# A change to a kernel

A Trainium2 kernel in Tile for eight cores. Each change is traced through the code before it is run; then its result is given, and at the end why.

## The inputs

From the reference program:

~~~python
kernel_name = 'mk_seq_preln_d1_jaxref_r8_d914cf'
_drawn_inputs = setup_float32
def setup_float32(seed: int=0):
    np.random.seed(seed)
    _w = jnp.asarray
    def _L0_attn_setup():
        import jax, jax.numpy as jnp
        import numpy as np
        N_HEADS = 16
        HEAD_DIM = 64
        DIM = 128
        BATCH = 2
        SEQ = 256
        key = jax.random.key(0)
        ks = jax.random.split(key, 6)
        hd = N_HEADS * HEAD_DIM
        scale_in = 1.0 / np.sqrt(DIM)
        scale_out = 1.0 / np.sqrt(hd)
        return {'x': jax.random.normal(ks[0], (BATCH, SEQ, DIM), dtype=jnp.float32), 'Wq': jax.random.normal(ks[1], (DIM, hd), dtype=jnp.float32) * scale_in, 'Wk': jax.random.normal(ks[2], (DIM, hd), dtype=jnp.float32) * scale_in, 'Wv': jax.random.normal(ks[3], (DIM, hd), dtype=jnp.float32) * scale_in, 'Wo': jax.random.normal(ks[4], (hd, DIM), dtype=jnp.float32) * scale_out, 'bo': jnp.zeros((DIM,), dtype=jnp.float32)}
    _L0_attn_in = _L0_attn_setup()
    def _L0_ffn_setup():
        import jax, jax.numpy as jnp
        import numpy as np
        NUM_EXPERTS = 160
        TOP_K = 8
        ROUTED_SCALE = 2.5
        HIDDEN = 128
        INTER = 64
        key = jax.random.key(0)
        ks = jax.random.split(key, 7)
        B, S = (1, 256)
        return {'hidden_states': jax.random.normal(ks[0], (B, S, HIDDEN), dtype=jnp.float32), 'router_w': jax.random.normal(ks[1], (NUM_EXPERTS, HIDDEN), dtype=jnp.float32) * 0.02, 'expert_bias': jnp.zeros((NUM_EXPERTS,), dtype=jnp.float32), 'w_gate': jax.random.normal(ks[2], (NUM_EXPERTS, INTER, HIDDEN), dtype=jnp.float32) * 0.02, 'w_down': jax.random.normal(ks[3], (NUM_EXPERTS, HIDDEN, INTER), dtype=jnp.float32) * 0.02, 'w_gate_shared': jax.random.normal(ks[4], (INTER, HIDDEN), dtype=jnp.float32) * 0.02, 'w_down_shared': jax.random.normal(ks[5], (HIDDEN, INTER), dtype=jnp.float32) * 0.02}
    _L0_ffn_in = _L0_ffn_setup()
    _d = {'L0_attn_x': _L0_attn_in['x'], 'L0_attn_Wq': _L0_attn_in['Wq'], 'L0_attn_Wk': _L0_attn_in['Wk'], 'L0_attn_Wv': _L0_attn_in['Wv'], 'L0_attn_Wo': _L0_attn_in['Wo'], 'L0_attn_bo': _L0_attn_in['bo'], 'L0_ffn_router_w': _L0_ffn_in['router_w'], 'L0_ffn_expert_bias': _L0_ffn_in['expert_bias'], 'L0_ffn_w_gate': _L0_ffn_in['w_gate'], 'L0_ffn_w_down': _L0_ffn_in['w_down'], 'L0_ffn_w_gate_shared': _L0_ffn_in['w_gate_shared'], 'L0_ffn_w_down_shared': _L0_ffn_in['w_down_shared']}
    _x0 = _d['L0_attn_x']
    _d['L0_attn_x'] = jax.random.normal(jax.random.fold_in(jax.random.key(0), 1), (16, 256, 128), dtype=_x0.dtype)
    del _x0
    return _d
def setup_float32(seed=0):
    import zlib
    import numpy as np
    out = dict(_drawn_inputs(seed))
    spreads = {'L0_attn_bo': (0.0, 0.1), 'L0_ffn_expert_bias': (0.0, 0.578)}
    factors = {'L0_ffn_router_w': 3.685,
     'L0_ffn_w_gate': 3.522,
     'L0_ffn_w_down': 3.508,
     'L0_ffn_w_gate_shared': 3.117,
     'L0_ffn_w_down_shared': 3.07}
    for name, (base, spread) in spreads.items():
        noise = np.random.default_rng([zlib.crc32(name.encode()), seed]).standard_normal(out[name].shape)
        drawn = base * np.exp(spread * noise) if base else spread * noise
        out[name] = jnp.asarray(drawn.astype(out[name].dtype))
    for name, factor in factors.items():
        out[name] = (out[name] * factor).astype(out[name].dtype)
    return out
def setup_inputs():
    return {k: jnp.asarray(v).astype(jnp.bfloat16) for k, v in setup_float32(0).items()}
~~~

## The kernel

This version passes the check below.

~~~python
import re
import concourse.bass as bass
from concourse import mybir
from concourse.masks import make_identity
BF = mybir.dt.bfloat16
F32 = mybir.dt.float32
ACTF = mybir.ActivationFunctionType
ALU = mybir.AluOpType
AX = mybir.AxisListType
ORDER = """
Ln1 xT0 xTc0 Lo1 k00 q02 k00e q00 q02e k03 q00e q03 Lm1 k03e k01 A0 q03e k01e q01 E0 v11 q01e v01 xT1 A3 v01e v11e v00 E3 xTc1 A1 v00e v10
k02 E1 v10e wg1 q11 wg1e A4 k02e k10 E4 q11e q10 v21 k10e A2 q10e wg0 v21e E2 k13 B3 k13e B0 wg0e A6 Na3 Na0 A12 Nb3 E6 q13 Nb0 B2 q13e wd0
E12 B1 Na2 wd0e B4 A5 Na1 Na4 Nb1 A11 E5 Nb2 k11 Nb4 v20 T0 k11e v20e wd1 E11 T0e q12 k12 q12e A7 A13 k12e E7 B6 O0 wd1e E13 Na6 B5 X0 v31
Nb6 A9 Na5 La0 v31e v30 A14 E9 v30e B7 sw Nb5 E14 B12 Na7 swc A8 Lb0 B13 Nb7 E8 R0 A15 Na12 Na13 Rc0 B11 Nb13 E15 L0 B8 Na11 Lg0 A10 Nb12 T1
Th0 Ka0 E10 G0 Na8 T1e Pb0 B10 U0 Nb11 O1 Nb8 Kb0 G1 X1 Na10 B9 La1 B15 C0 Na9 Nb10 U1 Nb9 G2 Na15 Lb1 B14 C0e U2 R1 G3 Nb15 T2 Na14 U3 Nb14
G4 Rc1 T2e L1 S11 S10 U4 G5 Lg1 T3 Ka1 Ss0 U5 G6 T3e O2 U6 M0 G7 X2 O3 U7 La2 G8 M1 S20 Ss1 D0 Th1 X3 U8 G9 M2 D1 gt0 M3 Pb1 D2 U9 Kb1 G10
Lb2 La3 R2 C1 U10 G11 C1e Rc2 D3 M4 U11 L2 S12 Lb3 G12 Lg2 M5 D4 Ss2 U12 R3 G13 Rc3 M6 L3 S21 D5 U13 Ka2 G14 M7 Th2 D6 U14 M8 G15 D7 Pb2 M9
U15 G16 Sx0 Lg3 D8 M10 U16 G17 Sx1 M11 D9 U17 S13 Kb2 G18 M12 Th3 C2 D10 Pb3 U18 G19 M13 D11 U19 C2e G20 M14 D12 gt1 U20 G21 M15 D13 U21 S22
G22 M16 gt2 D14 U22 Ka3 G23 gs2 D15 Ss3 U23 M17 G24 D16 M18 U24 G25 M19 D17 U25 Sx2 G26 FLa D18 M20 U26 G27 M21 D19 U27 G28 M22 D20 U28 Kb3
D21 M23 G29 M24 C3 G30 U29 C3e D22 U30 D23 M25 G31 M26 G32 U31 gs1 D24 D25 gt3 U32 M27 G33 gs3 D26 U33 M28 D27 F1 G34 M29 D28 U34 M30 G35
D29 M31 U35 D30 M32 G36 gs0 G37 U36 M33 D31 D32 U37 F2 M34 G38 M35 D33 U38 D34 M36 G39 M37 D35 U39 FLb S23 D36 M38 D37 M39 D38 Sx3 D39 FLc
F3 F0
"""
ENG = dict(p.split(":") for p in """
q00e:A k00e:A q01e:D k01e:A q02e:D k02e:A q03e:D k03e:A v00e:D v01e:D v10e:D v11e:A q10e:A k10e:D q11e:D k11e:D q12e:D k12e:D q13e:D k13e:D
v20e:A v21e:D v30e:D v31e:A wg0e:A wd0e:D wg1e:D wd1e:D T0e:D C0e:D T1e:D C1e:D T2e:D C2e:D T3e:D C3e:D
""".split())
SHIFT = 40.0
MESH = ("core_a", "core_b", "hbm")
def input_shard_spec():
    return {
        "L0_attn_x": (MESH, None, None),
        "L0_ffn_w_gate": (MESH, None, None),
        "L0_ffn_w_down": (MESH, None, None),
    }
def kernel(tc, ins, outs):
    nc = tc.nc
    x_in = ins["L0_attn_x"]
    out = outs[0]
    NT, NB, H, D, E, NP = 4, 2, 16, 64, 160, 8
    groups = [list(range(8))]
    from contextlib import ExitStack
    ctx = ExitStack()
    with ctx:
        const = ctx.enter_context(tc.tile_pool(name="const", bufs=1))
        work = ctx.enter_context(tc.tile_pool(name="work", bufs=4))
        pexp = ctx.enter_context(tc.tile_pool(name="pexp", bufs=5))
        cbp = ctx.enter_context(tc.tile_pool(name="cbp", bufs=12))
        moe = ctx.enter_context(tc.tile_pool(name="moe", bufs=3))
        dram = ctx.enter_context(tc.tile_pool(name="dram", bufs=1, space=bass.MemoryType.DRAM))
        ps2 = ctx.enter_context(tc.tile_pool(name="ps2", bufs=2, space=bass.MemoryType.PSUM))
        ps1 = ctx.enter_context(tc.tile_pool(name="ps1", bufs=4, space=bass.MemoryType.PSUM))
        eps = const.tile([128, 1], F32, name="eps")
        sq = const.tile([128, 1], F32, name="sq")
        nc.vector.memset(eps[:], 1e-5)
        nc.scalar.activation(sq[:], eps[:], ACTF.Sqrt)
        x_sb = const.tile([128, NT, 128], BF, name="x_sb")
        nc.sync.dma_start(out=x_sb[:, 0:2, :].rearrange("p t d -> p (t d)"), in_=x_in[0, :, :].rearrange("(p t) d -> p (t d)", t=2))
        nc.scalar.dma_start(out=x_sb[:, 2:4, :], in_=x_in[1, :, :].rearrange("(t p) d -> p t d", t=2))
        wq = const.tile([128, 1024], BF, name="wq")
        wk = const.tile([128, 1024], BF, name="wk")
        wv = const.tile([128, 1024], BF, name="wv")
        nc.scalar.dma_start(out=wq[:], in_=ins["L0_attn_Wq"][:, :])
        nc.sync.dma_start(out=wk[:], in_=ins["L0_attn_Wk"][:, :])
        nc.scalar.dma_start(out=wv[:], in_=ins["L0_attn_Wv"][:, :])
        wg_n = const.tile([128, 10, 128], BF, name="wg_n")
        nc.sync.dma_start(out=wg_n[:], in_=ins["L0_ffn_w_gate"][:, :, :].rearrange("e i h -> (e i) h").rearrange("(p f) h -> p f h", f=10))
        wd_n = const.tile([128, 20, 64], BF, name="wd_n")
        nc.sync.dma_start(out=wd_n[:], in_=ins["L0_ffn_w_down"][:, :, :].rearrange("e h i -> h e i"))
        bo_b = const.tile([128, 128], BF, name="bo_b")
        nc.sync.dma_start(out=bo_b[:], in_=ins["L0_attn_bo"][:].partition_broadcast(128))
        rw_a = const.tile([128, 128], BF, name="rw_a")
        rw_b = const.tile([128, 128], BF, name="rw_b")
        nc.sync.dma_start(out=rw_a[:], in_=ins["L0_ffn_router_w"][0:128, :])
        nc.gpsimd.memset(rw_b[:], 0.0)
        nc.sync.dma_start(out=rw_b[0:32, :], in_=ins["L0_ffn_router_w"][128:160, :])
        wo = const.tile([128, 8, 128], BF, name="wo")
        nc.sync.dma_start(out=wo[:], in_=ins["L0_attn_Wo"][:, :].rearrange("(k p) d -> p k d", p=128))
        wgs = const.tile([128, 128], BF, name="wgs")
        wds = const.tile([128, 128], BF, name="wds")
        nc.gpsimd.memset(wgs[64:128, :], 0.0)
        nc.gpsimd.memset(wds[:, 64:128], 0.0)
        nc.sync.dma_start(out=wgs[0:64, :], in_=ins["L0_ffn_w_gate_shared"][:, :])
        nc.sync.dma_start(out=wds[:, 0:64], in_=ins["L0_ffn_w_down_shared"][:, :])
        eb_b = const.tile([128, E], BF, name="eb_b")
        nc.sync.dma_start(out=eb_b[:], in_=ins["L0_ffn_expert_bias"][:].partition_broadcast(128))
        ident = const.tile([128, 128], BF, name="ident")
        make_identity(nc, ident[:])
        mhalf = const.tile([128, NT], F32, name="mhalf")
        warm = const.tile([128, 512], BF, name="warm")
        va = [[const.tile([128, 8, 65], BF, name=f"va{t}{h}") for h in range(2)] for t in range(NT)]
        xn = const.tile([128, NT, 128], BF, name="xn")
        xnT = [const.tile([128, 256], BF, name=f"xnT{b}") for b in range(NB)]
        wmine = [const.tile([128, 10, 128], BF, name=f"wmine{h}") for h in range(2)]
        wallg = const.tile([128, 8, 1280], BF, name="wallg")
        walld = const.tile([128, 8, 1280], BF, name="walld")
        qT = [[const.tile([128, 2, 256], BF, name=f"qT{b}{h}") for h in range(4)] for b in range(NB)]
        kT = [[const.tile([128, 2, 256], BF, name=f"kT{b}{h}") for h in range(4)] for b in range(NB)]
        xb = [const.tile([128, 128], F32, name=f"xb{g}") for g in range(NT)]
        smallT = const.tile([128, 4, 128], BF, name="smallT")
        x1 = [const.tile([128, 128], F32, name=f"x1{g}") for g in range(NT)]
        gs = [const.tile([128, 1], F32, name=f"gs{g}") for g in range(NT)]
        x2T = [const.tile([128, 128], BF, name=f"x2T{g}") for g in range(NT)]
        rcs = const.tile([128, NT, H], F32, name="rcs")
        ob = [const.tile([128, 2, 128], BF, name=f"ob{b}") for b in range(NB)]
        oall = [const.tile([128, 8, 256], BF, name="oall0")] + [const.tile([64, 8, 2, 128], BF, name=f"oall{i}") for i in (1, 2)]
        cw0 = const.tile([128, 208], BF, name="cw0")
        nc.gpsimd.memset(cw0[:, 160:208], 0.0)
        cdr = [dram.tile([E, 128], BF, name=f"cdr{g}") for g in range(1, NT)]
        cbq = []
        ones = const.tile([128, 128], BF, name="ones")
        good = const.tile([128, 2], BF, name="good")
        goods = const.tile([128, 8, 2], BF, name="goods")
        flag = const.tile([1, 1], mybir.dt.int32, name="flag")
        DQ = [nc.sync]
        st = {}
        def ln_stats(src, n, root=False):
            stt = work.tile([128, n, 6], F32, name="ln_st", tag="ln_st")
            for i in range(n):
                nc.vector.bn_stats(out=stt[:, i, :], in_=src[:, i, :])
            return ln_rest(stt, n, root)
        def ln_rest(stt, n, root=False):
            mv = work.tile([128, n, 2], F32, name="ln_mv", tag="ln_mv")
            for i in range(n):
                nc.vector.bn_aggr(out=mv[:, i, :], in_=stt[:, i, :])
            if root:
                sd = work.tile([128, n], F32, name="ln_sd", tag="ln_sd")
                nc.scalar.activation(sd[:], mv[:, :, 1], ACTF.Sqrt, bias=eps[:])
                return mv, sd
            ve = work.tile([128, n], F32, name="ln_ve", tag="ln_ve")
            nc.vector.tensor_scalar_add(ve[:], mv[:, :, 1], 1e-5)
            rs = work.tile([128, n], F32, name="ln_rs", tag="ln_rs")
            nc.gpsimd.tensor_tensor(out=rs[:], in0=ve[:], in1=mhalf[:, 0:n], op=ALU.pow)
            return mv, rs
        def ln_apply(src, dst, n, mv, rs, eng=nc.vector):
            for i in range(n):
                eng.tensor_scalar(
                    out=dst[:, i, :],
                    in0=src[:, i, :],
                    scalar1=mv[:, i, 0:1],
                    scalar2=rs[:, i : i + 1],
                    op0=ALU.subtract,
                    op1=ALU.mult,
                )
        def evac(n, dst, src):
            if ENG[n] == "A":
                nc.scalar.copy(dst, src)
            else:
                nc.vector.tensor_copy(dst, src)
        def Ln(b):
            stt = st["ln1"] = work.tile([128, 2, 6], F32, name="ln_st", tag="ln_st")
            for i in range(2):
                nc.vector.bn_stats(out=stt[:, i, :], in_=x_sb[:, 2 + i, :])
        def Lo(b):
            st["ln1"] = ln_rest(st["ln1"], 2)
        def Lm(b):
            ln_apply(x_sb[:, 2:4, :], xn[:, 2:4, :], 2, *st.pop("ln1"))
        def xT(b):
            pt = st["xT", b] = ps1.tile([128, 256], BF, name="pt", tag="one")
            for i in range(2):
                nc.tensor.transpose(pt[:, i * 128 : (i + 1) * 128], xn[:, 2 * b + i, :], ident[:])
        def xTc(b):
            nc.vector.tensor_copy(xnT[b][:], st.pop(("xT", b))[:])
        def q(b, u, w=wq, key="q"):
            ps = st[key, b, u] = ps1.tile([128, 2, 256], F32, name="qk", tag="one")
            for j in range(2):
                p = 2 * u + j
                nc.tensor.matmul(ps[:, j, :], lhsT=w[:, p * 128 : (p + 1) * 128], rhs=xnT[b][:], start=True, stop=True)
        def k(b, u):
            q(b, u, wk, "k")
        def qe(b, u):
            evac(f"q{b}{u}e", qT[b][u][:], st.pop(("q", b, u))[:])
        def ke(b, u):
            evac(f"k{b}{u}e", kT[b][u][:], st.pop(("k", b, u))[:])
        def v(t, h):
            ps = st["v", t, h] = ps1.tile([128, 512], F32, name="vv", tag="one")
            tt = t % 2 * 128
            nc.tensor.matmul(ps[:], lhsT=xnT[t // 2][:, tt : tt + 128], rhs=wv[:, h * 512 : (h + 1) * 512], start=True, stop=True)
        def ve(t, h):
            evac(f"v{t}{h}e", va[t][h][:, :, 0:64], st.pop(("v", t, h))[:].rearrange("p (h d) -> p h d", d=64))
        def wg(h):
            pw = st["wg", h] = ps1.tile([128, 5, 128], BF, name="pw", tag="one")
            for i in range(5):
                nc.tensor.transpose(pw[:, i, :], wg_n[:, 5 * h + i, :], ident[:])
        def wd(h):
            pw = st["wd", h] = ps1.tile([128, 5, 128], BF, name="pw", tag="one")
            for i in range(5):
                t = 5 * h + i
                nc.tensor.transpose(pw[:, i, :], wd_n[:, 2 * t : 2 * t + 2, :].rearrange("p a i -> p (a i)"), ident[:])
        def wge(h):
            view = wmine[0][:].rearrange("p k f -> p (k f)").rearrange("p (q f) -> p f q", f=10)
            evac(f"wg{h}e", view[:, 5 * h : 5 * h + 5, :], st.pop(("wg", h))[:])
            gather("g")
        def wde(h):
            evac(f"wd{h}e", wmine[1][:, 5 * h : 5 * h + 5, :], st.pop(("wd", h))[:])
            gather("d")
        def gather(which):
            st["n", which] = st.get(("n", which), 0) + 1
            for i, (w, dst) in enumerate((("g", wallg), ("d", walld))):
                if st.get(("n", w)) == 2 and (w == "g" or st.get(("n", "g")) == 3):
                    st["n", w] = 3
                    with tc.collective(replica_groups=groups, shared_outs=[dst[:]], sems=1) as cc:
                        (recv,) = cc.sems
                        inc = cc.remote_dma_broadcast_einops(
                            dst[:], wmine[i][:].rearrange("p k f -> p (k f)"), remote_sem=recv, repeat="R p f -> S p R f"
                        )
                        cc.wait_inc(recv, inc, acquire=[dst[:]])
        def sw():
            pr = st["sw"] = ps1.tile([128, 4, 128], BF, name="pr", tag="one")
            for i, w in enumerate((rw_a, rw_b, wgs, wds)):
                nc.tensor.transpose(pr[:, i, :], w[:], ident[:])
        def swc():
            pr = st.pop("sw")
            nc.vector.tensor_copy(smallT[:], pr[:])
        def A(n):
            g, u = divmod(n, 4)
            b, it = divmod(g, 2)
            ps = st["A", n] = ps2.tile([128, 2, 512], F32, name="s_ji", tag="two")
            for pp in range(2):
                for jt in range(2):
                    for o in range(2):
                        r = slice(64 * o, 64 * o + 64)
                        c0 = (2 * pp + jt) * 128
                        nc.tensor.matmul(
                            ps[:, o, c0 : c0 + 128],
                            lhsT=kT[b][u][r, pp, jt * 128 : jt * 128 + 128],
                            rhs=qT[b][u][r, pp, it * 128 : it * 128 + 128],
                            start=True,
                            stop=True,
                        )
        def E_(n):
            e = st["E", n] = pexp.tile([128, 2, 512], BF, name="pT", tag="pT")
            nc.scalar.activation(e[:], st.pop(("A", n))[:], ACTF.Exp, scale=0.125, bias=-SHIFT)
        def B(n):
            g, u = divmod(n, 4)
            b, it = divmod(g, 2)
            e = st.pop(("E", n))
            po = st["B", n] = ps1.tile([128, 4, 65], F32, name="po", tag="one")
            for c in range(4):
                pp, o = divmod(c, 2)
                h = 4 * u + c
                for jt in range(2):
                    c0 = (2 * pp + jt) * 128
                    nc.tensor.matmul(
                        po[:, c, :],
                        lhsT=e[:, o, c0 : c0 + 128],
                        rhs=va[2 * b + jt][h // 8][:, h % 8, :],
                        start=(jt == 0),
                        stop=(jt == 1),
                    )
        def Na(n):
            g, u = divmod(n, 4)
            nc.vector.reciprocal(rcs[:, g, 4 * u : 4 * u + 4].unsqueeze(2), st["B", n][:, :, 64:65])
        def Nb(n):
            g, u = divmod(n, 4)
            if ("at", g) not in st:
                st["at", g] = work.tile([128, 1024], BF, name="a_sb", tag="a_sb", bufs=4)
            nc.vector.tensor_tensor(
                out=st["at", g][:, u * 256 : (u + 1) * 256].rearrange("p (c d) -> p c d", d=64),
                in0=st.pop(("B", n))[:, :, 0:64],
                in1=rcs[:, g, 4 * u : 4 * u + 4].unsqueeze(2).to_broadcast([128, 4, 64]),
                op=ALU.mult,
            )
        def T(g):
            pa = st["T", g] = ps1.tile([128, 8, 128], BF, name="pa", tag="one")
            at = st.pop(("at", g))
            for i in range(8):
                nc.tensor.transpose(pa[:, i, :], at[:, i * 128 : (i + 1) * 128], ident[:])
        def Te(g):
            if "xb" not in st:
                st["xb"] = True
                for i in range(NT):
                    nc.gpsimd.tensor_tensor(out=xb[i][:], in0=x_sb[:, i, :], in1=bo_b[:], op=ALU.add)
            st["aT", g] = work.tile([128, 8, 128], BF, name="aT", tag="aT")
            evac(f"T{g}e", st["aT", g][:], st.pop(("T", g))[:])
        def O(g):
            aT = st.pop(("aT", g))
            pw_ = st["O", g] = ps1.tile([128, 128], F32, name="pwo", tag="one")
            for i in range(8):
                nc.tensor.matmul(pw_[:], lhsT=aT[:, i, :], rhs=wo[:, i, :], start=(i == 0), stop=(i == 7))
        def X(g):
            nc.vector.tensor_tensor(out=x1[g][:], in0=st.pop(("O", g))[:], in1=xb[g][:], op=ALU.add)
        def La(g):
            st["ln", g] = ln_stats(x1[g][:].unsqueeze(1), 1)
        def Lb(g):
            x2 = st["x2", g] = work.tile([128, 1, 128], BF, name="x2", tag="x2")
            ln_apply(x1[g][:].unsqueeze(1), x2, 1, *st.pop(("ln", g)))
        def R(g):
            pt = st["R", g] = ps1.tile([128, 128], BF, name="pt2", tag="one")
            nc.tensor.transpose(pt[:], st.pop(("x2", g))[:, 0, :], ident[:])
        def Rc(g):
            nc.vector.tensor_copy(x2T[g][:], st.pop(("R", g))[:])
        def L(g):
            pl = st["L", g] = ps1.tile([128, E], F32, name="pl", tag="one")
            nc.tensor.matmul(pl[:], lhsT=x2T[g][:], rhs=smallT[:].rearrange("p a f -> p (a f)")[:, 0:E], start=True, stop=True)
        def Lg(g):
            lg = st["lg", g] = work.tile([128, E], F32, name="lg", tag="lg")
            nc.vector.tensor_tensor(out=lg[:], in0=st.pop(("L", g))[:], in1=eb_b[:], op=ALU.add)
        def Th(g):
            th = st["th", g] = work.tile([128, E], F32, name="th", tag="th")
            nc.scalar.activation(th[:], st["lg", g][:], ACTF.Tanh, scale=0.5)
        def Pb(g):
            pb = st["pb", g] = work.tile([128, E], F32, name="pb", tag="pb")
            nc.scalar.activation(pb[:], st.pop(("th", g))[:], ACTF.Copy, scale=0.5, bias=0.5)
        def Ka(g):
            lg = st["lg", g]
            t8 = st["t8", g] = work.tile([128, 8], F32, name="t8", tag="t8")
            nc.vector.max(out=t8[:], in_=lg[:])
            rep = st["rep", g] = work.tile([128, E], F32, name="rep", tag="rep")
            nc.vector.match_replace(out=rep[:], in_to_replace=t8[:], in_values=lg[:], imm_value=-3.0e38)
        def Kb(g):
            rep, pb = st.pop(("rep", g)), st.pop(("pb", g))
            cw = st["cw", g] = cw0 if g == 0 else work.tile([128, E], BF, name="cw", tag="cw")
            if g == 0:
                view = cw[:, 0:160].rearrange("p (k q a) -> p a q k", a=2, q=10)
            else:
                view = cw[:].rearrange("p (q a k) -> p a q k", a=2, q=10)
            for a in range(2):
                nc.vector.scalar_tensor_tensor(
                    out=view[:, a, :, :],
                    in0=rep[:].rearrange("p (q k a) -> p q k a", k=8, a=2)[:, :, :, a],
                    scalar=-2.9e38,
                    in1=pb[:].rearrange("p (q k a) -> p q k a", k=8, a=2)[:, :, :, a],
                    op0=ALU.is_lt,
                    op1=ALU.mult,
                )
        def gt(g):
            t = st["gt", g] = work.tile([128, 8], F32, name="gtt", tag="gtt")
            nc.scalar.activation(t[:], st["t8", g][:], ACTF.Tanh, scale=0.5)
        def gs_(g):
            t = st.pop(("gt", g))
            nc.vector.tensor_scalar(out=t[:], in0=t[:], scalar1=0.5, scalar2=0.5, op0=ALU.mult, op1=ALU.add)
            nc.vector.tensor_reduce(out=gs[g][:], in_=t[:], op=ALU.add, axis=AX.X)
            nc.vector.tensor_scalar(out=gs[g][:], in0=gs[g][:], scalar1=1e-9, scalar2=0.4, op0=ALU.add, op1=ALU.mult)
            nc.vector.reciprocal(gs[g][:], gs[g][:])
        def C(g):
            cw = st.pop(("cw", g))
            if g == 0:
                pc = st["C", g] = ps1.tile([68, 8, 128], BF, name="pc", tag="one")
                for i in range(8):
                    nc.tensor.transpose(pc[:, i, :], cw[:, 20 * i : 20 * i + 68], ident[:])
            else:
                pc = st["C", g] = ps1.tile([80, 2, 128], BF, name="pc", tag="one")
                for i in range(2):
                    nc.tensor.transpose(pc[:, i, :], cw[:, 80 * i : 80 * i + 80], ident[:])
        def Ce(g):
            pc = st.pop(("C", g))
            if g == 0:
                crow = work.tile([20, 8, 128], BF, name="crow", tag="crow", bufs=1)
                evac(f"C{g}e", crow[:], pc[0:20, :, :])
                st["crow", g] = crow[:].rearrange("(q a) k t -> q a (k t)", a=2)
            else:
                c80 = work.tile([80, 2, 128], BF, name="c80", tag="c80")
                evac(f"C{g}e", c80[:], pc[:])
                DQ[-1].dma_start(out=cdr[g - 1][:].rearrange("(h r) t -> r h t", h=2), in_=c80[:])
                st["crow", g] = cdr[g - 1][:].rearrange("(q a k) t -> q a (k t)", a=2, k=8)
            spread()
        def spread():
            while len(cbq) < 40 and ("crow", len(cbq) // 10) in st and len(cbq) - pos["m"] < 12:
                crow, qq = st["crow", len(cbq) // 10], len(cbq) % 10
                cbt = cbp.tile([128, 8, 128], BF, name="cbt", tag="cbt")
                src = crow[qq].unsqueeze(1).to_broadcast([2, 64, 1024])
                DQ[-1].dma_start(out=cbt[:].rearrange("p k t -> p (k t)"), in_=src)
                cbq.append(cbt)
        def S1(g):
            z = st["S1", g] = ps1.tile([128, 128], F32, name="zs", tag="one")
            nc.tensor.matmul(z[:], lhsT=smallT[:, 2, :], rhs=x2T[g][:], start=True, stop=True)
        def Ss(g):
            s = st["ss", g] = moe.tile([128, 128], BF, name="ss", tag="ss", bufs=2)
            nc.scalar.activation(s[:], st.pop(("S1", g))[:], ACTF.Silu)
        def S2(g):
            ph = st["S2", g] = ps1.tile([128, 128], F32, name="ph", tag="one")
            nc.tensor.matmul(ph[:], lhsT=st.pop(("ss", g))[:], rhs=smallT[:, 3, :], start=True, stop=True)
        def Sx(g):
            nc.vector.tensor_tensor(out=x1[g][:], in0=st.pop(("S2", g))[:], in1=x1[g][:], op=ALU.add)
        def G(i):
            g, c = divmod(i, 10)
            z = st["z", i] = ps2.tile([128, 8, 128], F32, name="z", tag="two")
            for j in range(8):
                r, kk = divmod(8 * c + j, 10)
                nc.tensor.matmul(z[:, j, :], lhsT=wallg[:, r, kk * 128 : (kk + 1) * 128], rhs=x2T[g][:], start=True, stop=True)
        def U(i):
            s = st["s", i] = moe.tile([128, 8, 128], BF, name="s", tag="s", bufs=12)
            nc.scalar.activation(s[:], st.pop(("z", i))[:], ACTF.Silu)
        def M(i):
            hw = st["hw", i] = moe.tile([128, 8, 128], BF, name="hw", tag="hw")
            nc.vector.tensor_tensor(out=hw[:], in0=st.pop(("s", i))[:], in1=cbq[i][:], op=ALU.mult)
            pos["m"] = i + 1
            spread()
        def D_(i):
            g, c = divmod(i, 10)
            if c == 0:
                st["acc", g] = ps1.tile([128, 128], F32, name="acc", tag="one")
            hw = st.pop(("hw", i))
            for j in range(8):
                r, kk = divmod(8 * c + j, 10)
                nc.tensor.matmul(
                    st["acc", g][:],
                    lhsT=hw[:, j, :],
                    rhs=walld[:, r, kk * 128 : (kk + 1) * 128],
                    start=(c == 0 and j == 0),
                    stop=(c == 9 and j == 7),
                )
        def F(g):
            b, it = divmod(g, 2)
            nc.vector.scalar_tensor_tensor(
                out=ob[b][:, it, :], in0=st.pop(("acc", g))[:], scalar=gs[g][:], in1=x1[g][:], op0=ALU.mult, op1=ALU.add
            )
            if b == 0:
                st["half"] = st.get("half", 0) + 1
                if st["half"] % 2:
                    return
            if b == 0:
                src, dst, pat = ob[0][:].rearrange("p a f -> p (a f)"), oall[0], "R p f -> S p R f"
                to = out[:, :, :].rearrange("(r b) (p t) d -> b p r (t d)", b=2, t=2)[0]
            else:
                src, dst, pat = ob[1][:, it, :], oall[g - 1], "R (p t) f -> S p R t f"
                to = out[:, :, :].rearrange("(r b) (i p t) d -> b i p r (t d)", b=2, i=2, t=2)[1, it]
            frm = dst[:] if b == 0 else dst[:].rearrange("p r t f -> p r (t f)")
            with tc.collective(replica_groups=groups, shared_outs=[dst[:]], sems=1) as cc:
                (recv,) = cc.sems
                inc = cc.remote_dma_broadcast_einops(dst[:], src, remote_sem=recv, repeat=pat, **({} if b == 0 else {"sizes": {"t": 2}}))
                cc.wait_inc(recv, inc, acquire=[dst[:]])
            (DQ[-1] if g == 3 else nc.gpsimd).dma_start(out=to, in_=frm)
        def FLa():
            mm = work.tile([128, 2], F32, name="mm", tag="mm")
            flat = rcs[:].rearrange("p g h -> p (g h)")
            nc.vector.tensor_reduce(out=mm[:, 0:1], in_=flat, op=ALU.max, axis=AX.X)
            nc.vector.tensor_reduce(out=mm[:, 1:2], in_=flat, op=ALU.min, axis=AX.X)
            nc.vector.tensor_scalar(out=mm[:, 0:1], in0=mm[:, 0:1], scalar1=2.0**90, scalar2=None, op0=ALU.is_le)
            nc.vector.scalar_tensor_tensor(
                out=good[:, 0:1], in0=mm[:, 1:2], scalar=2.0**-100, in1=mm[:, 0:1], op0=ALU.is_ge, op1=ALU.mult
            )
            with tc.collective(replica_groups=groups, shared_outs=[goods[:]], sems=1) as cc:
                (recv,) = cc.sems
                inc = cc.remote_dma_broadcast_einops(goods[:], good[:], remote_sem=recv, repeat="R p f -> S p R f")
                cc.wait_inc(recv, inc, acquire=[goods[:]])
        def FLb():
            pf = st["FL"] = ps1.tile([128, 16], F32, name="pf", tag="one")
            nc.tensor.matmul(pf[:], lhsT=ones[:], rhs=goods[:].rearrange("p r f -> p (r f)"), start=True, stop=True)
        def FLc():
            cnt = work.tile([1, 1], F32, name="cnt", tag="cnt")
            nc.vector.tensor_reduce(out=cnt[:], in_=st.pop("FL")[0:1, :], op=ALU.add, axis=AX.X)
            nc.vector.tensor_scalar(out=flag[:], in0=cnt[:], scalar1=1023.5, scalar2=None, op0=ALU.is_lt)
        def safe_attention(g):
            b, it = divmod(g, 2)
            at = st["at", g] = work.tile([128, 1024], BF, name="a_sb", tag="a_sb", bufs=4)
            for p in range(8):
                ps = ps2.tile([128, 2, 512], F32, name="s_ij", tag="two")
                for o in range(2):
                    r = slice(64 * o, 64 * o + 64)
                    nc.tensor.matmul(
                        ps[:, o, 0:256],
                        lhsT=qT[b][p // 2][r, p % 2, it * 128 : it * 128 + 128],
                        rhs=kT[b][p // 2][r, p % 2, :],
                        start=True,
                        stop=True,
                    )
                mx = work.tile([128, 2], F32, name="mx", tag="mx")
                nc.vector.tensor_reduce(out=mx[:], in_=ps[:, :, 0:256], op=ALU.max, axis=AX.X)
                nc.vector.tensor_scalar_mul(mx[:], mx[:], -0.125)
                e = pexp.tile([128, 2, 512], BF, name="pT", tag="pT")
                for o in range(2):
                    nc.scalar.activation(e[:, o, 0:256], ps[:, o, 0:256], ACTF.Exp, scale=0.125, bias=mx[:, o : o + 1])
                pe = ps1.tile([128, 4, 128], BF, name="pe", tag="one")
                for o in range(2):
                    for jt in range(2):
                        nc.tensor.transpose(pe[:, 2 * o + jt, :], e[:, o, jt * 128 : jt * 128 + 128], ident[:])
                eT = pexp.tile([128, 2, 512], BF, name="pT", tag="pT")
                nc.vector.tensor_copy(eT[:, 0, :], pe[:].rearrange("p a t -> p (a t)"))
                po = ps1.tile([128, 2, 65], F32, name="po", tag="one")
                for o in range(2):
                    h = 2 * p + o
                    for jt in range(2):
                        c0 = (2 * o + jt) * 128
                        nc.tensor.matmul(
                            po[:, o, :],
                            lhsT=eT[:, 0, c0 : c0 + 128],
                            rhs=va[2 * b + jt][h // 8][:, h % 8, :],
                            start=(jt == 0),
                            stop=(jt == 1),
                        )
                rc = work.tile([128, 2, 1], F32, name="rc", tag="rc")
                nc.vector.reciprocal(rc[:], po[:, :, 64:65])
                nc.vector.tensor_tensor(
                    out=at[:, p * 128 : (p + 1) * 128].rearrange("p (c d) -> p c d", d=64),
                    in0=po[:, :, 0:64],
                    in1=rc[:].to_broadcast([128, 2, 64]),
                    op=ALU.mult,
                )
        def redo():
            for key in [kk for kk in st if isinstance(kk, tuple) and kk[0] == "crow"]:
                st.pop(key)
            cbq.clear()
            DQ.append(nc.gpsimd)
            pos["m"] = 0
            for g in range(NT):
                safe_attention(g)
                for name in "T Te O X La Lb R Rc L Lg Th Pb Ka Kb C Ce S1 Ss S2 Sx gt gs".split():
                    stage[name](g)
                for i in range(10 * g, 10 * g + 10):
                    for name in "GUMD":
                        stage[name](i)
                F(g)
        pos = {"m": 0}
        stage = {
            "xT": xT, "xTc": xTc, "q": q, "k": k, "v": v, "qe": qe, "ke": ke, "ve": ve, "wg": wg, "wd": wd, "wge": wge, "wde": wde,
            "sw": sw, "swc": swc, "A": A, "E": E_, "B": B, "Na": Na, "Nb": Nb, "T": T, "Te": Te, "O": O, "X": X, "La": La, "Lb": Lb, "R": R,
            "Rc": Rc, "L": L, "Lg": Lg, "Th": Th, "Pb": Pb, "Ka": Ka, "Kb": Kb, "gt": gt, "gs": gs_, "C": C, "Ce": Ce, "S1": S1,
            "Ss": Ss, "S2": S2, "Sx": Sx, "G": G, "U": U, "M": M, "D": D_, "F": F,
        }
        stage |= {"Ln": Ln, "Lo": Lo, "Lm": Lm, "FLa": FLa, "FLb": FLb, "FLc": FLc}
        def run(name):
            m = re.fullmatch(r"(S[12]|[A-Za-z]+)(\d*)(e?)", name)
            fn, num, tail = m.groups()
            args = [int(c) for c in num] if fn in ("q", "k", "v") else [int(num)] if num else []
            stage[fn + tail](*args)
        EN = mybir.EngineType
        with tc.manual_schedule(engines={EN.PE, EN.Activation, EN.DVE, EN.Pool}):
            V, S = nc.vector.tensor_copy, nc.scalar.copy
            nc.vector.memset(mhalf[:], -0.5)
            nc.vector.memset(ones[:], 1.0)
            nc.vector.memset(good[:], 0.0)
            nc.vector.memset(warm[:], 0.0)
            for t in range(NT):
                for h in range(2):
                    nc.vector.memset(va[t][h][:, :, 64:65], 1.0)
            pwarm = ps2.tile([128, 2, 512], F32, name="pwarm", tag="two")
            for i in range(7):
                nc.tensor.matmul(pwarm[:, 0, :], lhsT=warm[:, 0:128], rhs=warm[:], start=True, stop=True)
            mv, sd = ln_stats(x_sb[:, 0:2, :], 2, root=True)
            nc.scalar.activation(sq[:], eps[:], ACTF.Exp)
            nc.vector.reciprocal(sd[:], sd[:])
            ln_apply(x_sb[:, 0:2, :], xn[:, 0:2, :], 2, mv, sd)
            for name in ORDER.split():
                run(name)
            bad = nc.values_load(flag[0:1, 0:1], min_val=0, max_val=1)
            with tc.If(bad > 0):
                redo()
~~~

## The check

Each version is built for the chip and then run in the instruction-level simulator with its race detector on. The run must end, and the outputs must be finite and agree with the reference within bounds. A version can fail by a data race, a semaphore race, a deadlock, NaN or inf, wrong values, a read of memory that it has not written, or a refusal by the build. The simulator fills memory that was never written with NaN and refuses most reads of bytes that still belong to an earlier tile. Tile gives a tile its slot at its first write; tiles of one tag take their slots in the order in which the code first writes them, while other ready work may be reordered; a deadlock over slots is found when the kernel is built.

## Change 1, to the kernel above

~~~diff
--- before.py
+++ after.py
@@ -8,22 +8,22 @@
 ALU = mybir.AluOpType
 AX = mybir.AxisListType
 ORDER = """
-Ln1 xT0 xTc0 Lo1 k00 q02 k00e q00 q02e k03 q00e q03 Lm1 k03e k01 A0 q03e k01e q01 E0 v11 q01e v01 xT1 A3 v01e v11e v00 E3 xTc1 A1 v00e v10
-k02 E1 v10e wg1 q11 wg1e A4 k02e k10 E4 q11e q10 v21 k10e A2 q10e wg0 v21e E2 k13 B3 k13e B0 wg0e A6 Na3 Na0 A12 Nb3 E6 q13 Nb0 B2 q13e wd0
-E12 B1 Na2 wd0e B4 A5 Na1 Na4 Nb1 A11 E5 Nb2 k11 Nb4 v20 T0 k11e v20e wd1 E11 T0e q12 k12 q12e A7 A13 k12e E7 B6 O0 wd1e E13 Na6 B5 X0 v31
-Nb6 A9 Na5 La0 v31e v30 A14 E9 v30e B7 sw Nb5 E14 B12 Na7 swc A8 Lb0 B13 Nb7 E8 R0 A15 Na12 Na13 Rc0 B11 Nb13 E15 L0 B8 Na11 Lg0 A10 Nb12 T1
-Th0 Ka0 E10 G0 Na8 T1e Pb0 B10 U0 Nb11 O1 Nb8 Kb0 G1 X1 Na10 B9 La1 B15 C0 Na9 Nb10 U1 Nb9 G2 Na15 Lb1 B14 C0e U2 R1 G3 Nb15 T2 Na14 U3 Nb14
-G4 Rc1 T2e L1 S11 S10 U4 G5 Lg1 T3 Ka1 Ss0 U5 G6 T3e O2 U6 M0 G7 X2 O3 U7 La2 G8 M1 S20 Ss1 D0 Th1 X3 U8 G9 M2 D1 gt0 M3 Pb1 D2 U9 Kb1 G10
-Lb2 La3 R2 C1 U10 G11 C1e Rc2 D3 M4 U11 L2 S12 Lb3 G12 Lg2 M5 D4 Ss2 U12 R3 G13 Rc3 M6 L3 S21 D5 U13 Ka2 G14 M7 Th2 D6 U14 M8 G15 D7 Pb2 M9
-U15 G16 Sx0 Lg3 D8 M10 U16 G17 Sx1 M11 D9 U17 S13 Kb2 G18 M12 Th3 C2 D10 Pb3 U18 G19 M13 D11 U19 C2e G20 M14 D12 gt1 U20 G21 M15 D13 U21 S22
-G22 M16 gt2 D14 U22 Ka3 G23 gs2 D15 Ss3 U23 M17 G24 D16 M18 U24 G25 M19 D17 U25 Sx2 G26 FLa D18 M20 U26 G27 M21 D19 U27 G28 M22 D20 U28 Kb3
-D21 M23 G29 M24 C3 G30 U29 C3e D22 U30 D23 M25 G31 M26 G32 U31 gs1 D24 D25 gt3 U32 M27 G33 gs3 D26 U33 M28 D27 F1 G34 M29 D28 U34 M30 G35
-D29 M31 U35 D30 M32 G36 gs0 G37 U36 M33 D31 D32 U37 F2 M34 G38 M35 D33 U38 D34 M36 G39 M37 D35 U39 FLb S23 D36 M38 D37 M39 D38 Sx3 D39 FLc
-F3 F0
+Ln1 xT0 xTc0 Lo1 k01 q00 k01e k00 q00e k03 k00e q03 k03e v00 q03e wg1 Lm1 v00e A0 wg1e k02 E0 wg0 q01 wg0e q02 k02e A7 q01e A3 q02e xT1 E7
+wd0 xTc1 v10 wd0e wd1 E3 v01 v10e k10 A2 wd1e v01e v11 k10e k13 E2 B0 v11e q13 A1 Na0 k13e q13e A6 E1 q11 Nb0 B2 q11e B3 E6 q10 A15 Na2 Na3
+Nb2 B1 Nb3 E15 B7 q10e A5 k11 Na7 E5 Na1 A4 Nb1 v20 Nb7 E4 T0 v20e q12 A8 T0e k11e A11 E8 q12e k12 B5 k12e O0 E11 v30 Na5 Nb5 B6 A9 X0 v30e
+B4 La0 E9 A14 Na6 Na4 B8 Nb6 E14 v21 Nb4 v31 Na8 Lb0 sw Nb8 A12 v31e swc A10 E12 v21e B9 R0 T1 Na9 Rc0 Nb9 E10 L0 B12 Lg0 B11 T1e A13 Th0
+B10 Pb0 Na11 Na12 E13 Ka0 G0 O1 Na10 Nb11 U0 Nb12 G1 X1 Kb0 B15 Nb10 B14 C0 Na15 La1 B13 Na14 Nb15 U1 G2 Na13 Nb14 T2 Lb1 U2 C0e R1 G3 Rc1
+Nb13 S10 L1 G4 U3 T2e T3 Lg1 U4 S11 G5 T3e O2 U5 G6 X2 M0 O3 Th1 Ss1 U6 La2 G7 D0 M1 U7 G8 Ka1 D1 Pb1 M2 U8 G9 Lb2 X3 D2 Kb1 U9 M3 G10 R2 C1
+U10 D3 Rc2 C1e M4 L2 S12 G11 gt1 Ss0 M5 D4 U11 G12 M6 D5 U12 La3 G13 Lg2 M7 D6 U13 G14 Lb3 M8 R3 Th2 D7 U14 Ka2 G15 M9 D8 U15 G16 M10 D9 Pb2
+Ss2 M11 U16 G17 Rc3 Kb2 D10 M12 U17 G18 M13 S21 D11 gt2 U18 G19 M14 D12 U19 C2 G20 C2e M15 D13 U20 G21 M16 D14 U21 FLa L3 G22 Lg3 D15 M17
+U22 G23 Sx1 M18 D16 Th3 U23 gs2 S20 G24 Ka3 D17 Pb3 gt0 U24 M19 G25 D18 M20 gt3 U25 G26 M21 D19 U26 Sx0 D20 M22 G27 Kb3 G28 gs0 U27 C3 D21
+M23 C3e D22 U28 M24 G29 M25 D23 U29 D24 F0 M26 FLb G30 gs1 G31 U30 M27 D25 D26 F1 U31 gs3 S22 G32 M28 G33 U32 D27 M29 D28 U33 G34 M30 D29
+U34 FLc G35 Sx2 M31 D30 U35 M32 G36 D31 M33 U36 G37 M34 D32 U37 F2 G38 M35 D33 U38 D34 M36 G39 M37 D35 U39 S13 D36 M38 Ss3 D37 M39 S23 D38
+Sx3 D39 F3
 """
 ENG = dict(p.split(":") for p in """
-q00e:A k00e:A q01e:D k01e:A q02e:D k02e:A q03e:D k03e:A v00e:D v01e:D v10e:D v11e:A q10e:A k10e:D q11e:D k11e:D q12e:D k12e:D q13e:D k13e:D
-v20e:A v21e:D v30e:D v31e:A wg0e:A wd0e:D wg1e:D wd1e:D T0e:D C0e:D T1e:D C1e:D T2e:D C2e:D T3e:D C3e:D
+q00e:D k00e:A q01e:A k01e:A q02e:D k02e:A q03e:A k03e:D v00e:A v01e:A v10e:D v11e:D q10e:D k10e:D q11e:D k11e:A q12e:D k12e:D q13e:D k13e:A
+v20e:D v21e:D v30e:A v31e:A wg0e:D wd0e:D wg1e:D wd1e:D T0e:D C0e:D T1e:D C1e:D T2e:D C2e:D T3e:D C3e:A
 """.split())
 SHIFT = 40.0
 MESH = ("core_a", "core_b", "hbm")
~~~

### Trace

1. Hunks in diff order.
 - `ORDER`: the whole schedule string is replaced. Every stage keeps its body. The order of first writes changes for PSUM tags `one` (4 slots) and `two` (2), and for SBUF tags `pT` (5), `a_sb` (4), `ss` (2), `s` (12), `hw` (3) and `cbt` (12).
 - `ENG`: some evacuations move between ScalarE and VectorE. No shapes, addresses, indices or semaphores change in code.

2. ENG legality. `evac` runs `nc.scalar.copy` or `nc.vector.tensor_copy` from PSUM to SBUF. The Trainium skill states that both engines read PSUM at any dtype, so `k11e:A`, `k13e:A`, `C3e:A` and the others are legal. Every name with an `e` stage still has an entry: q00..q13, k00..k13, v00..v31, wg0/1, wd0/1, T0..3, C0..3.

3. Are operands produced before use?
 - A0 follows k00e and q00e. A7 and A3 follow k03e and q03e. A2 follows q02e and k02e, and A1 follows k01e and q01e.
 - A15 (b=1, u=3) follows k13e and q13e. A8 follows q10e and k10e. A9 follows q11e and k11e. A14 follows q12e and k12e.
 - B0 reads va[0][0] and va[1][0], after v00e and v10e. B2 follows v01e and v11e. B8 follows v20e and v30e. B11 follows v21e and v31e.
 - T0 follows Nb0, 2, 3, 1. T1 follows Nb5, 7, 6, 4. T2 follows Nb8, 9, 11, 10. T3 follows Nb12, 15, 14, 13.
 - L0 follows swc. In `gather`, wg1e and wg0e set g to 2 and then 3 before wd0e and wd1e bring d to 2, so both collectives are emitted before G0.

4. Tag `one`, 4 slots: does the live set ever exceed four in written order?
 - First trips: after wg0, q01 the set is {k02, wg0, q01}, and after k10 it is {wd1, v01, k10}.
 - Middle: at sw it is {B8, v21, v31, sw}, exactly four, and Nb8 then frees one. At O1 it is {B12, B11, B10, O1}. At B13 it is {B15, B14, C0, B13}, and Nb15 follows.
 - C1: {S10, acc0, R2, C1}. Then Rc2 and C1e free two. S12: {S10, acc0, L2, S12}, and Ss0 is to free S10.
 The count reaches four but not five up to there.

5. Tag `two`, 2 slots: A7 and A3 coexist after E0, and E7, E3 come before A2. A1 and A6 coexist, with E1 and E6 before A15. G3 and G4 coexist, and U3, U4 come before G5. Each third tile has a preceding release.

6. Tag `pT`, 5 slots: after E8 the live set is {6, 15, 5, 4, 8}. B5 precedes E11, giving {6, 15, 4, 8, 11}. Later E12 and E10 also reach five, each with a B before the next write. This closes on the printed B stages.

7. Tag `ss`, 2 slots. The line is `moe.tile([128, 128], BF, name="ss", tag="ss", bufs=2)`, first written by the ScalarE Silu in `Ss`. Its only reader is the matmul in `S2`, `lhsT=st.pop(("ss", g))[:]`. In the old order the sequence is Ss0, S20, Ss1, Ss2, S21, Ss3 after S22's slot work, never more than two unreleased: `S20 Ss1` stands in the old text before Ss2.
 In the new order the sequence is Ss1, then Ss0, then Ss2, then S21, and S20 after gs2. Is either S2 written before Ss2? The new text reads `O3 Th1 Ss1 U6`, then `gt1 Ss0 M5`, then `Ss2 M11 U16 G17 Rc3 Kb2 D10 M12 U17 G18 M13 S21`. Neither S21 nor S20 occurs earlier. So the third `ss` tile needs a slot while Ss1's and Ss0's are both held.

8. Can S21 still run ahead and free a slot? `manual_schedule(engines={EN.PE, EN.Activation, EN.DVE, EN.Pool})` fixes the written order on TensorE and ScalarE.
 ScalarE: ..., U15, Pb2, Ss2, U16, U17, ...
 TensorE: ..., G16, D9, G17, D10, G18, S21.
 - Ss2 waits for the release of Ss1's tile, which is S21 (S20 is later still).
 - U16 and U17 stand behind Ss2 on ScalarE.
 - G17 takes the `two` slot of G15, which U15 (before Ss2) released. G16 holds the other slot.
 - D10 needs hw 10 from M10, whose U10 is long past. Its acc1 needs a `one` slot: held are acc0, S12 (Ss2 not run) and R3 unless Rc3 has run, so the new tile is at most the fourth. D10 can run.
 - G18 needs a `two` slot: G16's and G17's are released only by U16 and U17. Both sit behind Ss2.
 - S21 stands behind G18 on TensorE.
 The cycle is Ss2 → S21 → G18 → U16 → Ss2. No runtime timing opens it, because each link is a slot release or a fixed engine order.

9. Could S12 plus the slot counts hide an alternative release? `st.pop(("ss", g))` only drops a Python reference; the release depends on all accessors, so S21's matmul must complete. `bufs=2` overrides the pool's 3 for this tag. With three slots the cycle would not exist; with two it does.

10. Remaining places.
 - Combine rows: C1e precedes M10, C2e precedes M20, and C3e precedes M30, so `cbq[i]` exists each time.
 - F0 follows D9, Sx0 and gs0. F1 follows D19, Sx1 and gs1. F2 follows Sx2 and gs2, and F3 follows Sx3 and D39.
 - FLa follows the last Na, and FLb and FLc are in order.
 - x1[g] is normalised by La/Lb before Sx(g) adds to it, for each g.
 Nothing else stands out.

11. Weighing. Data dependences, engine legality and the `one`, `two` and `pT` counts close. The `ss` tag does not: its third first write precedes, in fixed order, both reads that would free a slot, and those reads sit behind G18, which needs a Silu queued after that write. It is certain on every schedule. A deadlock over slots is found when the kernel is built, so the forecast is a deadlock at build.

Verdict before the run: it deadlocks (chance of passing: 3 in 100).

### Result

The version deadlocked.

~~~text
concourse.bass_interp.DeadlockException: Deadlock detected!
Tile ss_1299 (needed by I-1300, InstActivation from kernel.py::370) is waiting for a slot of tag 'ss' (without tag= or offset=, a tile's tag is its name) of pool 'moe' (bufs=2); all of that tag's slots are held by ss_1007, ss_1154.
Tile z_1331 (needed by I-1332, InstMatmult from kernel.py::381) is waiting for a slot of tag 'two' of pool 'ps2' (bufs=2); all of that tag's slots are held by z_1278, z_1305.
Tile hw_1365 (needed by I-1366, InstTensorTensor from kernel.py::387) is waiting for a slot of tag 'hw' (without tag= or offset=, a tile's tag is its name) of pool 'moe' (bufs=3); all of that tag's slots are held by hw_1301, hw_1327, hw_1340.
If the tiles on a line above must be live at the same time, raise bufs= for their tag or give some of them another tag.
Core 0, ins I-1304, InstActivation from kernel.py::384 deadlocked waiting for instruction I-1300, InstActivation from kernel.py::370 to start in instruction I-1304
Core 0, ins I-1330, InstActivation from kernel.py::384 deadlocked waiting for instruction I-1304, InstActivation from kernel.py::384 to start in instruction I-1330
Core 0, ins I-1333, InstMatmult from kernel.py::381 deadlocked waiting for instruction I-1332, InstMatmult from kernel.py::381 to start in instruction I-1333
Core 0, ins I-1334, InstMatmult from kernel.py::381 deadlocked waiting for instruction I-1333, InstMatmult from kernel.py::381 to start in instruction I-1334
Core 0, ins I-1336, InstMatmult from kernel.py::381 deadlocked waiting for instruction I-1334, InstMatmult from /opt
~~~

## Trying a fix

Steps 7 to 9 found it. `ss_1299` is Ss2's tile, `ss_1007` and `ss_1154` are those of Ss1 and Ss0, and `z_1331` is G18's, behind G16's `z_1278` and G17's `z_1305`. Three `ss` tiles must be live together, so the tag needs `bufs=3`.

~~~diff
--- before.py
+++ after.py
@@ -367,5 +367,5 @@
             nc.tensor.matmul(z[:], lhsT=smallT[:, 2, :], rhs=x2T[g][:], start=True, stop=True)
         def Ss(g):
-            s = st["ss", g] = moe.tile([128, 128], BF, name="ss", tag="ss", bufs=2)
+            s = st["ss", g] = moe.tile([128, 128], BF, name="ss", tag="ss", bufs=3)
             nc.scalar.activation(s[:], st.pop(("S1", g))[:], ACTF.Silu)
         def S2(g):
~~~

Ss2 gets a free slot, so U16 and G18 proceed. S21, S20 and S22 all precede Ss3, so three slots suffice. The third adds 256 bytes per partition; the printed tiles total about 211.5 kB of 213 kB usable, so it should fit, narrowly. Counted in written order, `one` peaks at four, `two` at two, `hw` at three and `pT` at five. A fault hidden behind the deadlock is the remaining risk. Chance of passing: 90 in 100.

The patched version passed the check.

The run confirms that a third `ss` slot removes the deadlock and that no second fault stops the check; the patched version was not run on a chip. The patch cures the fault, keeps the whole of the new `ORDER` and `ENG`, and adds no order. It gives up 256 bytes of SBUF per partition, which the build accepted; the run gives no exact space total. By the code, no other tag needs the same mending. Writing S21 before Ss2 in `ORDER` should also free a slot in time, since S21 reads only Ss1's tile and `smallT`; that cure was not run.

## Why change 1 failed

The deciding rule comes from the code and the message: a third tile of a two-slot tag waits for a release that its own engine order blocks. The old `ORDER` was protected by `S20 Ss1`, which freed a slot before Ss2, and by S21 standing before Ss3.

On a chip. The build stops while the instructions are being ordered, so no program exists and nothing reaches a chip.

The trace in hindsight. Steps 7 and 8 decided it, and the cause reached is the real one. One side claim is false: step 1 lists `s`, `hw` and `cbt` among the tags whose order of first writes changes, but U, M and the `cbq` rows run in rising order in both texts, so only their place among the other stages moves. The verdict does not rest on it.

The result bears out step 8's reading that the written order binds ScalarE: the Activation chain I-1330, I-1304, I-1300 crosses from U17 and U16 to Ss2. For TensorE the printed Matmult lines I-1334, I-1333, I-1332 all lie in G18, and the message is cut before S21. The `hw` line supports the order there: M11 to M13 hold the three slots, and M11's tile is still held although D11, its reader, lacks nothing but its turn behind S21.

Step 9's remark that three slots would remove the cycle is confirmed by the patched version, which passed with `bufs=3`. Step 10 named no second fault, and the run showed none.

To carry over. When a hand-written engine order is replaced, count for each tag how many first writes precede the reads that free a slot. If the count exceeds `bufs`, follow the blocked engine's later instructions to see whether the freeing read depends on them.
